# A change to a kernel

A Trainium2 kernel in Tile for eight cores. Each change is traced through the code before it is run; then its result is given, and at the end why.

## The inputs

From the reference program:

~~~python
kernel_name = 'mk_recurrent_d1_jaxref_r4_e6720c'
~~~

The reference program's inputs, by name, type and shape, before any split over the cores:

~~~text
L0_attn_x: bfloat16 [1, 2048, 512]
L0_attn_W_DQ: bfloat16 [128, 512]
L0_attn_W_UQ: bfloat16 [2048, 128]
L0_attn_W_QR: bfloat16 [1024, 128]
L0_attn_W_DKV: bfloat16 [128, 512]
L0_attn_W_UK: bfloat16 [2048, 128]
L0_attn_W_UV: bfloat16 [2048, 128]
L0_attn_W_KR: bfloat16 [64, 512]
L0_attn_W_O: bfloat16 [512, 2048]
L0_ffn_weight: bfloat16 [512, 512]
L0_ffn_lora_A: bfloat16 [8, 16, 512]
L0_ffn_lora_B: bfloat16 [8, 512, 16]
L0_ffn_router_w: bfloat16 [8, 512]
~~~

## The kernel

This version passes the check below.

~~~python
import math
import ml_dtypes
import numpy as np
import concourse.bass as bass
import concourse.tile as tile
from concourse import mybir
BF = mybir.dt.bfloat16
F32 = mybir.dt.float32
ALU = mybir.AluOpType
ACT = mybir.ActivationFunctionType
ENG = mybir.EngineType
GROUP = [list(range(8))]
D = 512
H = 16
NQ = 256
SCALE = 1.0 / math.sqrt(192.0)
CLIP = 80.0
PIECES = ((3, 0), (2, 0), (1, 0), (0, 1), (0, 0))
LIMITS = (math.exp(60.0), 1.0e5)
HI = math.exp(CLIP * SCALE)
LO = math.exp(-CLIP * SCALE)
def input_shard_spec():
    eight = ("core_a", "core_b", "hbm")
    return {
        "L0_attn_W_UQ": (eight, None),
        "L0_attn_W_UK": (eight, None),
        "L0_attn_W_QR": (eight, None),
        "L0_attn_W_UV": (eight, None),
        "L0_attn_W_O": (None, eight),
        "L0_ffn_weight": (eight, None),
    }
def _consts():
    bf = ml_dtypes.bfloat16
    ident = np.eye(128)
    p = np.zeros((64, 64))
    prot = np.zeros((64, 64))
    for j in range(32):
        p[2 * j, j] = 1
        p[2 * j + 1, 32 + j] = 1
        prot[2 * j + 1, j] = -1
        prot[2 * j, 32 + j] = 1
    perm2 = np.zeros((128, 256))
    for b in range(2):
        perm2[64 * b : 64 * b + 64, 64 * b : 64 * b + 64] = p
        perm2[64 * b : 64 * b + 64, 128 + 64 * b : 128 + 64 * b + 64] = prot
    permk = np.zeros((128, 128))
    permk[:64] = np.concatenate([p, prot], axis=1)
    fold = np.tile(np.eye(64), (2, 2))
    cb = np.concatenate([ident, perm2, permk, fold], axis=1).astype(bf)
    inv = 10000.0 ** (-np.arange(0, 64, 2, dtype=np.float32) / 64)
    f = inv[np.arange(128) % 32]
    cfk = np.zeros((8, 128, 256), np.float32)
    cfq = np.zeros((8, 128, 512), np.float32)
    cm = np.zeros((8, 128, 16), np.float32)
    for r in range(8):
        ang = (8 * np.arange(NQ) + r).astype(np.float32)[None, :] * f[:, None]
        cfq[r, :, :256] = np.cos(ang)
        cfq[r, :, 256:] = np.sin(ang)
        ang = (256 * r + np.arange(NQ)).astype(np.float32)[None, :] * f[:64, None]
        cfk[r] = np.concatenate([np.cos(ang), np.sin(ang)], axis=0)
        cm[r] = HI * ((8 * np.arange(16)[None, :] + r) >= np.arange(128)[:, None])
    return cb, cfk, cfq.astype(bf), cm.astype(bf)
def kernel(tc: tile.TileContext, ins: dict, outs: list) -> None:
    nc = tc.nc
    out = outs[0]
    a = {k.replace("L0_", ""): v[:] for k, v in ins.items()}
    cb_np, cfk_np, cfq_np, cm_np = _consts()
    cb_d = nc.inline_tensor(cb_np, name="cbt")
    cfk_d = nc.inline_tensor(cfk_np, name="cfkt")
    cfq_d = nc.inline_tensor(cfq_np, name="cfqt")
    cm_d = nc.inline_tensor(cm_np, name="cmt")
    pid = nc.sync.partition_id()
    with (
        tc.sbuf_pool(name="w", bufs=1) as w,
        tc.sbuf_pool(name="work", bufs=2) as wk,
        tc.psum_pool(name="ps", bufs=2) as ps,
    ):
        wall = w.tile([128, 8, 512], BF, name="wall")
        kc = w.tile([128, 8, NQ], BF, name="kc")
        kr = w.tile([128, 8, NQ], BF, name="kr")
        cn = w.tile([128, 8, NQ], BF, name="cn")
        wfall = w.tile([128, 8, 4, 64], BF, name="wfall")
        bm = w.tile([128, 8, 2, D], BF, name="bm")
        ytiles = [w.tile([128, 8, D], BF, name=f"yall{i}") for i in range(2)]
        ylast = w.tile([128, 8, D], BF, name="ylast")
        rows = lambda t0, t1: (t0[0:64], t0[64:128], t1[0:64], t1[64:96], t1[96:128])
        yall, ysafe = rows(*ytiles), rows(wall, ylast)
        flags = w.tile([16, 8, 32], BF, name="flags")
        with (
            tc.collective(
                replica_groups=GROUP,
                shared_outs=[t[:] for t in (wall, kc, kr, cn, wfall, bm, flags, *ytiles, ylast)],
                sems=17,
            ) as cc,
        ):
            sems = iter(cc.sems)
            yall, ysafe = (dict(zip(PIECES, y)) for y in (yall, ysafe))
            with tc.manual_schedule(engines={ENG.PE, ENG.Activation, ENG.DVE, ENG.Pool, ENG.SP}):
                flag, with_maxima = body(
                    tc, nc, cc, sems, a, out, w, wk, ps, pid,
                    (cb_d, cfk_d, cfq_d, cm_d), (wall, kc, kr, cn, wfall, bm, flags, yall, ysafe),
                )
            unsafe = nc.values_load(flag, min_val=0, max_val=1)
            with tc.If(unsafe != 0, preferred_fallthrough_block=False):
                with_maxima()
def body(tc, nc, cc, sems, a, out, w, wk, ps, pid, consts, shared):
    cb_d, cfk_d, cfq_d, cm_d = consts
    wall, kc, kr, cn, wfall, bm, flags, yall, ysafe = shared
    def send(dst, src, pattern, **sizes):
        sem = next(sems)
        inc = cc.remote_dma_broadcast_einops(dst, src, remote_sem=sem, repeat=pattern, sizes=sizes or None)
        return lambda: cc.wait_inc(sem, inc, acquire=[dst])
    def load(eng, shape, name, src, dtype=BF):
        t = w.tile(shape, dtype, name=name)
        eng.dma_start(out=t[:], in_=src)
        return t
    def mine(src):
        return src[bass.ds(pid, 1)][0]
    heads = lambda ap: ap.rearrange("(h p) c -> p h c", p=128)
    x = a["attn_x"][0]
    cb = load(nc.scalar, [128, 640], "cb", cb_d[:])
    wkr = load(nc.sync, [64, D], "wkr", a["attn_W_KR"])
    wuq = load(nc.scalar, [128, 2, 128], "wuq", heads(a["attn_W_UQ"]))
    wuk = load(nc.scalar, [128, 2, 128], "wuk", heads(a["attn_W_UK"]))
    wqr = load(nc.scalar, [128, 128], "wqr", a["attn_W_QR"])
    xk = w.tile([128, 2, D], BF, name="xk")
    xkv = x.rearrange("(r b p) d -> r b p d", b=2, r=8)
    for b in range(2):
        nc.sync.dma_start(out=xk[:, b, :], in_=xkv[bass.ds(pid, 1), b][0])
    xq = w.tile([128, 2, D], BF, name="xq")
    xqv = x.rearrange("(b p r) d -> r b p d", b=2, r=8)
    nc.sync.dma_start(out=xq[:, 1, :], in_=xqv[bass.ds(pid, 1), 1][0])
    wdkv = load(nc.sync, [128, D], "wdkv", a["attn_W_DKV"])
    cfk = load(nc.sync, [128, 256], "cfk", mine(cfk_d), F32)
    wdq = load(nc.sync, [128, D], "wdq", a["attn_W_DQ"])
    cfq = load(nc.sync, [128, 512], "cfq", mine(cfq_d))
    cm = load(nc.sync, [128, 16], "cm", mine(cm_d))
    nc.scalar.preload_act_table_set("natural_log_exp_and_others")
    ident = cb[:, 0:128]
    perm2 = cb[:, 128:384]
    permk = cb[0:64, 384:512]
    fold = cb[:, 512:640]
    ones = w.tile([128, 128], BF, name="ones")
    nc.gpsimd.memset(ones[:], 1.0)
    eps = w.tile([128, 1], F32, name="eps")
    nc.vector.memset(eps[:], 1e-5)
    def bank(dt=F32, tag="S"):
        return ps.tile([128, 512 if dt == F32 else 1024], dt, tag=tag, name=tag, bufs=dict(S=4, O=2, M=2)[tag])
    def small(dt=F32):
        return bank(dt)
    def misc(dt=F32):
        return bank(dt, "M")
    zero = w.tile([128, 256], BF, name="zero")
    nc.vector.memset(zero[:], 0.0)
    def warm(n):
        t = bank(tag="O")
        for _ in range(n):
            nc.tensor.matmul(t[:, 0:256], zero[:, 0:128], zero[:], start=True, stop=True)
    warm(12)
    flat = lambda t: t.rearrange("p a b -> p (a b)")
    wkrT = w.tile([128, 4, 128], BF, name="wkrT")
    t = small()
    for k in range(4):
        nc.tensor.matmul(
            t[:, 128 * k : 128 * k + 128], wkr[:, 128 * k : 128 * k + 128], permk, start=True, stop=True
        )
    nc.scalar.copy(out=flat(wkrT[:]), in_=t[:])
    wme = w.tile([128, 512], BF, name="wme")
    twme = small()
    for u in range(2):
        nc.tensor.matmul(
            twme[:, 128 * u : 128 * u + 128], wuq[:, u, :], wuk[:, u, :], start=True, stop=True
        )
    nc.tensor.matmul(twme[:, 256:512], wqr[:], perm2, start=True, stop=True)
    nc.scalar.copy(out=wme[:], in_=twme[:])
    got_w = send(wall[:], wme[:], "R p f -> S p R f")
    warm(4)
    wdkvT = w.tile([128, 4, 128], BF, name="wdkvT")
    tdkv = misc(BF)
    for k in range(4):
        nc.tensor.transpose(tdkv[:, 128 * k : 128 * k + 128], wdkv[:, 128 * k : 128 * k + 128], ident)
    class Norm:
        def __init__(self, xt, name):
            self.x = xt
            self.st = w.tile([128, 2, 6], F32, name="st" + name)
            self.mv = w.tile([128, 2, 2], F32, name="mv" + name)
            self.rs = w.tile([128, 2], F32, name="rs" + name)
            self.xn = w.tile([128, 2, D], BF, name="xn" + name)
            self.xT = w.tile([128, 4, NQ], BF, name="xT" + name)
        def stats(self, b):
            nc.vector.bn_stats(out=self.st[:, b, :], in_=self.x[:, b, :])
        def aggr(self, *bs):
            for b in bs:
                nc.vector.bn_aggr(out=self.mv[:, b, :], in_=self.st[:, b, :])
        def rstd(self, bs):
            nc.scalar.activation(out=self.rs[:, bs], in_=self.mv[:, bs, 1], func=ACT.Ln, bias=eps[:])
            nc.scalar.activation(out=self.rs[:, bs], in_=self.rs[:, bs], func=ACT.Exp, scale=-0.5)
        def apply(self, *bs):
            for b in bs:
                nc.vector.tensor_scalar(
                    self.xn[:, b, :], self.x[:, b, :], self.mv[:, b, 0:1], self.rs[:, b : b + 1],
                    ALU.subtract, ALU.mult,
                )
        def transpose(self, b, copy, t):
            for k in range(4):
                nc.tensor.transpose(
                    t[:, 128 * k : 128 * k + 128], self.xn[:, b, 128 * k : 128 * k + 128], ident
                )
            copy(
                out=self.xT[:, :, 128 * b : 128 * b + 128],
                in_=t[:, 0:512].rearrange("p (a b) -> p a b", a=4),
            )
    nk, nq = Norm(xk, "k"), Norm(xq, "q")
    for b in range(2):
        nk.stats(b)
        nk.aggr(b)
        nk.rstd(slice(b, b + 1))
    nc.scalar.copy(out=flat(wdkvT[:]), in_=tdkv[:, 0:512])
    warm(1)
    nk.apply(0, 1)
    nk.transpose(0, nc.vector.tensor_copy, small(BF))
    nk.transpose(1, nc.scalar.copy, small(BF))
    nq.stats(1)
    nq.aggr(1)
    nq.rstd(slice(1, 2))
    nq.apply(1)
    wdqT = w.tile([128, 4, 128], BF, name="wdqT")
    tdq = misc(BF)
    for k in range(4):
        nc.tensor.transpose(tdq[:, 128 * k : 128 * k + 128], wdq[:, 128 * k : 128 * k + 128], ident)
    warm(1)
    kc_me = w.tile([128, NQ], BF, name="kc_me")
    kr_me = w.tile([128, NQ], BF, name="kr_me")
    cn_me = w.tile([128, NQ], BF, name="cn_me")
    t = small()
    for k in range(4):
        nc.tensor.matmul(t[:, 0:NQ], wdkvT[:, k, :], nk.xT[:, k, :], start=k == 0, stop=k == 3)
    nc.scalar.copy(out=kc_me[:], in_=t[:, 0:NQ])
    got_kc = send(kc[:], kc_me[:], "R p f -> S p R f")
    t = small()
    for k in range(4):
        nc.tensor.matmul(t[:, 0:NQ], wkrT[:, k, :], nk.xT[:, k, :], start=k == 0, stop=k == 3)
    parts = wk.tile([128, NQ], BF, name="parts")
    nc.vector.tensor_tensor(parts[:], t[:, 0:NQ], cfk[:], ALU.mult)
    nc.scalar.copy(out=flat(wdqT[:]), in_=tdq[:, 0:512])
    nq.transpose(1, nc.vector.tensor_copy, small(BF))
    t = small()
    nc.tensor.matmul(t[:, 0:NQ], fold, parts[:], start=True, stop=True)
    nc.scalar.copy(out=kr_me[:], in_=t[:, 0:NQ])
    got_kr = send(kr[:], kr_me[:], "R p f -> S p R f")
    first_late = cc.last_trigger
    t = small(BF)
    for b in range(2):
        nc.tensor.transpose(t[:, 128 * b : 128 * b + 128], kc_me[:, 128 * b : 128 * b + 128], ident)
    nc.scalar.copy(out=cn_me[:], in_=t[:, 0:256])
    got_cn = send(cn[:], cn_me[:], "R p f -> S p R f")
    def follow(dma):
        tc.add_manual_dep(
            dma.ins, first_late.ins.name,
            mybir.DependencyInfo(mybir.DependencyClass.Sync, mybir.DependencyReason.DATA),
            reason="after the keys",
        )
    follow(nc.sync.dma_start(out=xq[:, 0, :], in_=xqv[bass.ds(pid, 1), 0][0]))
    wf = w.tile([64, D], BF, name="wf")
    follow(nc.sync.dma_start(out=wf[:], in_=a["ffn_weight"]))
    la = load(nc.sync, [128, D], "la", a["ffn_lora_A"].rearrange("e r d -> (e r) d"))
    rw = load(nc.sync, [8, D], "rw", a["ffn_router_w"])
    wo = load(nc.sync, [128, 4, 256], "wo", a["attn_W_O"].rearrange("(t p) c -> p t c", p=128))
    wuv = load(nc.sync, [128, 2, 128], "wuv", heads(a["attn_W_UV"]))
    lb = w.tile([128, 4, 8, 16], BF, name="lb")
    for k in range(4):
        nc.sync.dma_start(
            out=lb[:, k],
            in_=a["ffn_lora_B"][:, 128 * k : 128 * k + 128, :].rearrange("e p r -> p e r"),
        )
    xe = w.tile([128, 4, 256], BF, name="xe")
    xev = x.rearrange("(c q r) (h e) -> r h q c e", c=4, r=8, h=2)
    for h in range(2):
        nc.sync.dma_start(out=xe[64 * h : 64 * h + 64], in_=xev[bass.ds(pid, 1), h][0])
    xs = w.tile([128, 2, 128], BF, name="xs")
    xsv = x[0:512].rearrange("(v q r) (h e) -> r h q v e", v=2, r=8, h=4)
    for h in range(4):
        nc.sync.dma_start(out=xs[32 * h : 32 * h + 32], in_=xsv[bass.ds(pid, 1), h][0])
    xqT = nq.xT
    cq = w.tile([128, NQ], BF, name="cq")
    def q_latent(b, t):
        for k in range(4):
            nc.tensor.matmul(
                t[:, 0:128], wdqT[:, k, :], xqT[:, k, 128 * b : 128 * b + 128], start=k == 0, stop=k == 3
            )
        nc.vector.tensor_copy(out=cq[:, 128 * b : 128 * b + 128], in_=t[:, 0:128])
    q_latent(1, small())
    got_w()
    qc = w.tile([128, H, NQ], BF, name="qc")
    qr = w.tile([128, 8, NQ], BF, name="qr")
    def q_content(c, g, tile_=misc):
        cols = slice(64 * c, 64 * c + 64)
        t = tile_()
        for u in range(8):
            nc.tensor.matmul(
                t[:, 64 * u : 64 * u + 64], wall[:, u, 128 * g : 128 * g + 128], cq[:, cols],
                start=True, stop=True,
            )
        yield
        (nc.vector.tensor_copy if c < 2 or g and c < 3 else nc.scalar.copy)(
            out=qc[:, 8 * g : 8 * g + 8, cols], in_=t[:].rearrange("p (h q) -> p h q", q=64)
        )
    def q_rope(c, g, tile_=misc):
        cols = slice(64 * c, 64 * c + 64)
        t = tile_()[:].rearrange("p (v u q) -> p v u q", v=2, u=4)
        for v in range(2):
            for u in range(4):
                nc.tensor.matmul(
                    t[:, v, u], wall[:, 4 * g + u, 256 + 128 * v : 384 + 128 * v], cq[:, cols],
                    start=True, stop=True,
                )
        yield
        parts = wk.tile([128, 2, 4, 64], BF, name="qparts")
        for v in range(2):
            nc.vector.tensor_tensor(
                parts[:, v], t[:, v],
                cfq[:, 256 * v + 64 * c : 256 * v + 64 * c + 64].unsqueeze(1).to_broadcast([128, 4, 64]),
                ALU.mult,
            )
        nc.vector.tensor_tensor(qr[:, 4 * g : 4 * g + 4, cols], parts[:, 0], parts[:, 1], ALU.add)
    def q_turn():
        nq.stats(0)
        nq.aggr(0)
        yield
        nq.rstd(slice(0, 1))
        yield
        nq.apply(0)
        yield
    def q_late():
        nq.transpose(0, nc.vector.tensor_copy, misc(BF))
        yield
    def q_late2():
        q_latent(0, misc())
        yield
    def run(*tasks):
        for t in tasks:
            next(t)
        for t in tasks:
            next(t, None)
    for g in range(2):
        run(q_rope(3, g, lambda: bank(tag="O")), q_content(3, g, small))
    state = {}
    def share_ffn():
        wf_me = w.tile([128, 4, 64], BF, name="wf_me")
        t = misc(BF)
        for k in range(4):
            nc.tensor.transpose(
                t[:, 64 * k : 64 * k + 64], wf[:, 128 * k : 128 * k + 128], ident[0:64, 0:64]
            )
        yield
        nc.vector.tensor_copy(out=flat(wf_me[:]), in_=t[:, 0:256])
        state["wf"] = send(wfall[:], wf_me[:], "R p k f -> S p R k f")
    woT = w.tile([128, 2, D], BF, name="woT")
    b_me = w.tile([128, 2, D], BF, name="b_me")
    def turn_wo(u):
        t = misc(BF)
        for k in range(4):
            nc.tensor.transpose(t[:, 128 * k : 128 * k + 128], wo[:, k, 128 * u : 128 * u + 128], ident)
        yield
        nc.vector.tensor_copy(out=woT[:, u, :], in_=t[:, 0:512])
    def absorb_vo(u):
        t = misc()
        nc.tensor.matmul(t[:], wuv[:, u, :], woT[:, u, :], start=True, stop=True)
        yield
        nc.scalar.copy(out=b_me[:, u, :], in_=t[:])
        if u == 1:
            state["bm"] = send(bm[:], b_me[:], "R p v f -> S p R v f")
    laT = w.tile([128, 4, 136], BF, name="laT")
    lbT = w.tile([128, D], BF, name="lbT")
    axT = w.tile([128, 2, 128], BF, name="axT")
    gate = w.tile([128, 4, 256], F32, name="gate")
    def turn_a():
        t = misc(BF)
        for k in range(4):
            nc.tensor.transpose(t[:, 136 * k : 136 * k + 128], la[:, 128 * k : 128 * k + 128], ident)
            nc.tensor.transpose(
                t[:, 136 * k + 128 : 136 * k + 136], rw[:, 128 * k : 128 * k + 128], ident[0:8, 0:8]
            )
        yield
        nc.vector.tensor_copy(out=flat(laT[:]), in_=t[:, 0:544])
    def turn_b():
        t = misc(BF)
        for u in range(4):
            nc.tensor.transpose(
                t[:, 128 * u : 128 * u + 128], lb[:, u].rearrange("p e r -> p (e r)"), ident
            )
        yield
        nc.vector.tensor_copy(out=lbT[:], in_=t[:, 0:512])
    ax = w.tile([128, 2, 8, 16], BF, name="ax")
    def route():
        t = misc()[:, 0:272].rearrange("p (b f) -> p b f", b=2)
        for b in range(2):
            for k in range(4):
                nc.tensor.matmul(
                    t[:, b], xqT[:, k, 128 * b : 128 * b + 128], laT[:, k, :], start=k == 0, stop=k == 3
                )
        yield
        lg = wk.tile([128, 2, 8], F32, name="lg")
        nc.vector.tensor_copy(out=lg[:], in_=t[:, :, 128:136])
        axu = wk.tile([128, 2, 128], F32, name="axu")
        nc.scalar.copy(out=axu[:], in_=t[:, :, 0:128])
        top = wk.tile([128, 2, 8], F32, name="top")
        for b in range(2):
            nc.vector.max(out=top[:, b], in_=lg[:, b])
        dl = wk.tile([128, 2, 8], F32, name="dl")
        nc.vector.tensor_tensor(dl[:], lg[:], top[:, :, 0:1].to_broadcast([128, 2, 8]), ALU.subtract)
        pr = wk.tile([128, 2, 8], F32, name="pr")
        nc.scalar.activation(out=pr[:], in_=dl[:], func=ACT.Exp)
        two = wk.tile([128, 2, 8], F32, name="two")
        nc.vector.memset(two[:, :, 2:8], -3.0e38)
        nc.vector.tensor_copy(out=two[:, :, 0:2], in_=top[:, :, 0:2])
        rest = wk.tile([128, 2, 8], F32, name="rest")
        for b in range(2):
            nc.vector.match_replace(
                out=rest[:, b], in_to_replace=two[:, b], in_values=lg[:, b], imm_value=-3.0e38
            )
        keep = wk.tile([128, 2, 8], F32, name="keep")
        nc.vector.tensor_tensor(keep[:], lg[:], rest[:], ALU.not_equal)
        yield
        wd = wk.tile([128, 2, 8], F32, name="wd")
        nc.vector.tensor_tensor(wd[:], pr[:], keep[:], ALU.mult)
        sm = wk.tile([128, 2], F32, name="sm")
        nc.vector.reduce_sum(out=sm[:], in_=wd[:], axis=mybir.AxisListType.X)
        rc = wk.tile([128, 2], F32, name="rc")
        nc.vector.reciprocal(out=rc[:], in_=sm[:])
        for b in range(2):
            nc.vector.tensor_scalar(wd[:, b], wd[:, b], rc[:, b : b + 1], 2.0, ALU.mult, ALU.mult)
        for b in range(2):
            nc.vector.tensor_tensor(
                ax[:, b], axu[:, b].rearrange("p (e r) -> p e r", e=8),
                wd[:, b].unsqueeze(2).to_broadcast([128, 8, 16]), ALU.mult,
            )
    def route_end():
        t = misc(BF)
        for b in range(2):
            nc.tensor.transpose(
                t[:, 128 * b : 128 * b + 128], ax[:, b].rearrange("p e r -> p (e r)"), ident
            )
        yield
        nc.vector.tensor_copy(out=flat(axT[:]), in_=t[:, 0:256])
    def gate_of(b):
        if b == 1:
            state["wf"]()
        z = misc()
        for u in range(2):
            c = 2 * b + u
            if c:
                groups = [[(slice(64 * c, 64 * c + 64), 256 * u, 256, 64 * h, h) for h in range(2)]]
            else:
                groups = [
                    [(slice(32 * v, 32 * v + 32), 128 * v, 128, 32 * h, h) for h in range(4)] for v in range(2)
                ]
            for parts, k in [(parts, k) for parts in groups for k in range(5)]:
                for q, col, n, p, h in parts:
                    o = z[p : p + q.stop - q.start, col : col + n]
                    if k < 4:
                        rhs = wfall[:, n // 64 * h : n // 64 * h + n // 64, k, :]
                        nc.tensor.matmul(o, xqT[:, k, q], rhs, start=k == 0, stop=False)
                    else:
                        nc.tensor.matmul(
                            o, axT[:, b, q.start - 128 * b : q.stop - 128 * b], lbT[:, n * h : n * h + n],
                            start=False, stop=True,
                        )
        yield
        zc = wk.tile([128, 512], F32, name="zc")
        sg = wk.tile([128, 512], F32, name="sgate")
        nc.vector.tensor_scalar(zc[:], z[:], -80.0, None, ALU.max)
        yield
        nc.scalar.activation(out=sg[:], in_=zc[:], func=ACT.Exp, scale=-1.0)
        yield
        nc.scalar.activation(out=sg[:], in_=sg[:], func=ACT.Ln, bias=1.0)
        yield
        nc.scalar.activation(out=sg[:], in_=sg[:], func=ACT.Exp, scale=-1.0)
        nc.gpsimd.tensor_tensor(
            gate[:, 2 * b : 2 * b + 2, :], zc[:].rearrange("p (a b) -> p a b", a=2),
            sg[:].rearrange("p (a b) -> p a b", a=2), ALU.mult,
        )
    lo, hi = slice(0, 64), slice(64, 128)
    def blk(tile_, j, rows):
        return tile_[rows, j // 2, 128 * (j % 2) : 128 * (j % 2) + 128]
    def width(c, j):
        return 64 - 16 * max(0, j - 4 * c)
    def scores(pair):
        tiles = []
        for c, j in pair:
            wd = width(c, j)
            q = slice(64 * c + 64 - wd, 64 * c + 64)
            s = [bank(), bank()]
            for g in range(2):
                nc.tensor.matmul(
                    s[g][:, 0 : 8 * wd], blk(kc, j, slice(0, 128)), qc[:, 8 * g : 8 * g + 8, q],
                    start=True, stop=False,
                )
            tiles.append((c, j, wd, q, s))
        for c, j, wd, q, s in tiles:
            for g, rows in enumerate((lo, hi)):
                nc.tensor.matmul(
                    s[g][:, 0 : 8 * wd], blk(kr, j, rows), qr[rows, :, q], start=False, stop=True
                )
        return tiles
    def exps(c, j, wd, q, s):
        pt = wk.tile([128, 1024], BF, name="pt", bufs=6)
        for g in range(2):
            nc.scalar.activation(
                out=pt[:, 8 * wd * g : 8 * wd * g + 8 * wd], in_=s[g][:, 0 : 8 * wd], func=ACT.Exp, scale=SCALE
            )
        return pt
    def clip(p3, diagonal):
        if diagonal:
            nc.vector.scalar_tensor_tensor(
                out=p3[:, :, 0:16], in0=p3[:, :, 0:16], scalar=LO,
                in1=cm[:].unsqueeze(1).to_broadcast([128, p3.shape[1], 16]), op0=ALU.max, op1=ALU.min,
            )
            p3 = p3[:, :, 16:]
        if p3.shape[2]:
            nc.vector.tensor_scalar(p3, p3, HI, LO, ALU.min, ALU.max)
    def soft(c, j, wd, pt):
        p3 = pt[:, 0 : 16 * wd].rearrange("p (h q) -> p h q", h=H)
        clip(p3, j >= 4 * c)
        odd = j % 2
        key = ("acc", c, odd)
        if j < 2:
            state[key] = p3
        elif j < 4:
            first, state[key] = state[key], wk.tile([128, H, 64], BF, name=f"acc{odd}")
            (nc.gpsimd if odd else nc.vector).tensor_tensor(state[key][:], first, p3, ALU.add)
        else:
            acc = state[key][:, :, 64 - wd :]
            (nc.gpsimd if odd and j < 4 * c + 3 else nc.vector).tensor_tensor(acc, acc, p3, ALU.add)
        return p3
    def half_blocks(v):
        return [[(0, 32), (1, 32)], [(2, 32), (3, 16)]] if v else [[(0, 32), (1, 16)]]
    def half_scores(v):
        banks = []
        for blocks in half_blocks(v):
            pair = [bank(), bank()]
            for j, wd in blocks:
                q = slice(32 * v + 32 - wd, 32 * v + 32)
                for g in range(2):
                    o = pair[g][:, 256 * (j % 2) : 256 * (j % 2) + 8 * wd]
                    nc.tensor.matmul(
                        o, blk(kc, j, slice(0, 128)), qc[:, 8 * g : 8 * g + 8, q],
                        start=(j, wd) == blocks[0], stop=False,
                    )
            banks.append((blocks, pair))
        for blocks, pair in banks:
            for j, wd in blocks:
                q = slice(32 * v + 32 - wd, 32 * v + 32)
                for g, rows in enumerate((lo, hi)):
                    o = pair[g][:, 256 * (j % 2) : 256 * (j % 2) + 8 * wd]
                    nc.tensor.matmul(o, blk(kr, j, rows), qr[rows, :, q], start=False, stop=(j, wd) == blocks[1])
        return banks
    def half_soft(v, banks):
        out_ = []
        for blocks, pair in banks:
            pt = wk.tile([128, 2, 512], BF, name="pth", bufs=4)
            n = 256 + 8 * blocks[1][1]
            for g in range(2):
                nc.scalar.activation(out=pt[:, g, 0:n], in_=pair[g][:, 0:n], func=ACT.Exp, scale=SCALE)
            for j, wd in blocks:
                ps_ = []
                for g in range(2):
                    p3 = pt[:, g, 256 * (j % 2) : 256 * (j % 2) + 8 * wd].rearrange("p (h q) -> p h q", h=8)
                    clip(p3, j >= 2 * v)
                    ps_.append(p3)
                out_.append((j, wd, ps_))
        return out_
    def half_values(v, probs_):
        o = bank(tag="O")[:].rearrange("p (h q) -> p h q", q=32)
        l = misc()[:].rearrange("p (h q) -> p h q", q=32)
        n = len(probs_)
        for dst, sums in ((l, True), (o, False)):
            for g in range(2):
                for i, (j, wd, ps_) in enumerate(probs_):
                    nc.tensor.matmul(
                        dst[:, 8 * g : 8 * g + 8, 32 - wd :], ones[:] if sums else blk(cn, j, slice(0, 128)),
                        ps_[g], start=i == 0, stop=i == n - 1,
                    )
        return o, l
    def half_normalise(v, o, l):
        oT = wk.tile([128, H, 32], BF, name="oTh")
        rl = wk.tile([128, 512], F32, name="rl")[:].rearrange("p (h q) -> p h q", q=32)
        steps = [invert(rl[:, hs], l[:, hs]) for hs in (slice(0, 8), slice(8, 16))]
        for _ in range(2):
            for step in steps:
                next(step, None)
        for g in range(2):
            hs = slice(8 * g, 8 * g + 8)
            nc.vector.tensor_tensor(oT[:, hs], o[:, hs], rl[:, hs], ALU.mult)
        return oT
    def store(dst, y, row, parts):
        send(dst, y[:], "R (h p) f -> S p R (h f)", h=parts)()
        n = dst.shape[0]
        half = n // 2 if row == 512 else n
        put(dst[0:half], row)
        if waiting:
            put(*waiting.pop())
        if half < n:
            waiting.append((dst[half:n], row + 8 * half))
    waiting = []
    def put(src, row):
        n = 8 * src.shape[0]
        nc.sync.dma_start(out=out[0][row : row + n].rearrange("(q r) d -> q r d", r=8), in_=src)
    def half_project(v, oT, ys=yall):
        t = misc()
        for u in range(H):
            for h in range(4):
                nc.tensor.matmul(
                    t[32 * h : 32 * h + 32, 0:128], oT[:, u, :],
                    bm[:, u % 8, u // 8, 128 * h : 128 * h + 128], start=u == 0, stop=u == H - 1,
                )
        sg = wk.tile([128, 128], F32, name="sgh")
        nc.vector.tensor_tensor(sg[:], t[:, 0:128], gate[:, 0, 128 * v : 128 * v + 128], ALU.mult)
        y = wk.tile([128, 128], BF, name="yh")
        nc.vector.tensor_tensor(y[:], sg[:], xs[:, v, :], ALU.add)
        store(ys[0, v], y, 256 * v, 4)
    def values(c, j, p3):
        wd = width(c, j)
        if j == 0:
            state["o", c] = [
                bank(tag="O")[:].rearrange("p (h q) -> p h q", q=64) for _ in range(2)
            ]
        first, last = j == 0, j == 4 * c + 3
        o0, o1 = (o[:, :, 64 - wd :] for o in state["o", c])
        for g, o in enumerate((o0, o1)):
            nc.tensor.matmul(
                o, blk(cn, j, slice(0, 128)), p3[:, 8 * g : 8 * g + 8, :], start=first, stop=last
            )
    def release(c):
        osb = state["osb", c] = wk.tile([128, H, 64], F32, name="osb", bufs=1)
        for g in range(2):
            (nc.vector.tensor_copy if g else nc.scalar.copy)(out=osb[:, 8 * g : 8 * g + 8, :], in_=state["o", c][g])
    watch = w.tile([128, 2, 10], F32, name="watch")
    nc.vector.memset(watch[:], 0.0)
    turns = iter(range(10))
    def invert(dst, src):
        i = next(turns)
        nc.scalar.activation(out=dst, in_=src, func=ACT.Ln, accum_out=watch[:, 1, i : i + 1])
        yield
        nc.scalar.activation(out=dst, in_=dst, func=ACT.Exp, scale=-1.0, accum_out=watch[:, 0, i : i + 1])
    def combine(c):
        acc = state["acc", c, 0]
        nc.vector.tensor_tensor(acc[:], acc[:], state["acc", c, 1][:], ALU.add)
        state["oT", c] = wk.tile([128, H, 64], BF, name="oT", bufs=3)
    def normalise(c, g):
        hs = slice(8 * g, 8 * g + 8)
        l = misc()
        nc.tensor.matmul(
            l[:], ones[:], state["acc", c, 0][:, hs].rearrange("p h q -> p (h q)"), start=True, stop=True
        )
        yield
        rl = wk.tile([128, 512], F32, name="rl")
        for _ in invert(rl[:], l[:]):
            pass
        yield
        src = state["osb", c][:, hs] if ("osb", c) in state else state["o", c][g]
        nc.vector.tensor_tensor(
            state["oT", c][:, hs], src, rl[:].rearrange("p (h q) -> p h q", q=64), ALU.mult
        )
    def project(c, ys=yall):
        if c == 3 and ys is yall:
            state["bm"]()
        oT = state["oT", c]
        t = misc()
        for u in range(H):
            for h in range(2):
                nc.tensor.matmul(
                    t[64 * h : 64 * h + 64, 0:256], oT[:, u, :],
                    bm[:, u % 8, u // 8, 256 * h : 256 * h + 256], start=u == 0, stop=u == H - 1,
                )
        yield
        sg = wk.tile([128, 256], F32, name="sg")
        nc.vector.tensor_tensor(sg[:], t[:, 0:256], gate[:, c, :], ALU.mult)
        y = wk.tile([128, 256], BF, name="y")
        nc.vector.tensor_tensor(y[:], sg[:], xe[:, c, :], ALU.add)
        store(ys[c, 0], y, 512 * c, 2)
    def with_maxima():
        never = w.tile([128, 16], F32, name="never")
        nc.vector.tensor_scalar(never[:], cm[:], 0.0, -1.0e30, ALU.is_equal, ALU.mult)
        def clipped(c, j, g):
            wd = width(c, j)
            q = slice(64 * c + 64 - wd, 64 * c + 64)
            rows = (lo, hi)[g]
            s = bank()
            o = s[:, 0 : 8 * wd]
            nc.tensor.matmul(
                o, blk(kc, j, slice(0, 128)), qc[:, 8 * g : 8 * g + 8, q], start=True, stop=False
            )
            nc.tensor.matmul(o, blk(kr, j, rows), qr[rows, :, q], start=False, stop=True)
            sc = wk.tile([128, 512], F32, name="zc")[:].rearrange("p (h q) -> p h q", h=8)
            nc.vector.tensor_scalar(
                sc[:, :, 64 - wd :], o.rearrange("p (h q) -> p h q", h=8), CLIP, -CLIP, ALU.min, ALU.max
            )
            if j >= 4 * c:
                d = sc[:, :, 64 - wd : 80 - wd]
                nc.vector.tensor_tensor(d, d, never[:].unsqueeze(1).to_broadcast([128, 8, 16]), ALU.add)
            return sc[:, :, 64 - wd :], wd
        for c in (3, 2, 1, 0):
            oT = state["oT", c] = wk.tile([128, H, 64], BF, name="oT", bufs=3)
            for g in range(2):
                hs = slice(8 * g, 8 * g + 8)
                top = wk.tile([128, 2, 4, 64], BF, name="qparts")[:].rearrange("p v u q -> p (v u) q")
                nc.vector.memset(top, -1.0e30)
                for j in range(4 * c + 4):
                    sc, wd = clipped(c, j, g)
                    nc.vector.tensor_tensor(top[:, :, 64 - wd :], top[:, :, 64 - wd :], sc, ALU.max)
                t = misc(BF)
                for k in range(4):
                    nc.tensor.transpose(
                        t[:, 128 * k : 128 * k + 128], flat(top)[:, 128 * k : 128 * k + 128], ident
                    )
                rows = wk.tile([128, 4], F32, name="rowmax")
                nc.vector.reduce_max(
                    out=rows[:], in_=t[:, 0:512].rearrange("p (k n) -> p k n", k=4), axis=mybir.AxisListType.X
                )
                rep = wk.tile([128, 2, 512], BF, name="pth", bufs=4)[:, 0].rearrange("p (k n) -> p k n", k=4)
                nc.vector.tensor_copy(out=rep, in_=rows[:].unsqueeze(2).to_broadcast([128, 4, 128]))
                t = misc()
                for k in range(4):
                    nc.tensor.matmul(t[:, 128 * k : 128 * k + 128], rep[:, k, :], ident, start=True, stop=True)
                m = wk.tile([128, 512], F32, name="sgate")[:].rearrange("p (h q) -> p h q", h=8)
                nc.vector.tensor_copy(out=flat(m), in_=t[:])
                o = bank(tag="O")[:].rearrange("p (h q) -> p h q", q=64)
                l = misc()[:].rearrange("p (h q) -> p h q", q=64)
                for j in range(4 * c + 4):
                    sc, wd = clipped(c, j, g)
                    nc.vector.tensor_tensor(sc, sc, m[:, :, 64 - wd :], ALU.subtract)
                    p = wk.tile([128, 2, 512], BF, name="pth", bufs=4)[:, 0].rearrange("p (h q) -> p h q", h=8)
                    nc.scalar.activation(out=p[:, :, 64 - wd :], in_=sc, func=ACT.Exp, scale=SCALE)
                    for dst, lhs in ((o, blk(cn, j, slice(0, 128))), (l, ones[:])):
                        nc.tensor.matmul(
                            dst[:, :, 64 - wd :], lhs, p[:, :, 64 - wd :], start=j == 0, stop=j == 4 * c + 3
                        )
                rl = wk.tile([128, 512], F32, name="rl")[:].rearrange("p (h q) -> p h q", h=8)
                nc.scalar.activation(out=rl, in_=l, func=ACT.Ln)
                nc.scalar.activation(out=rl, in_=rl, func=ACT.Exp, scale=-1.0)
                nc.vector.tensor_tensor(oT[:, hs], o, rl, ALU.mult)
            if c:
                for _ in project(c, ysafe):
                    pass
            else:
                for v in (1, 0):
                    half_project(v, oT[:, :, 32 * v : 32 * v + 32], ysafe)
    got_kc()
    got_kr()
    got_cn()
    order = (3, 2, 1)
    pairs = [((c, j), (c, j + 1)) for c in order for j in range(0, 4 * c + 4, 2)]
    first_of = {c: next(i for i, p in enumerate(pairs) if p[0][0] == c) for c in order}
    n = len(pairs)
    work = [
        q_content(2, 0), q_rope(2, 0),
        q_content(2, 1), q_rope(2, 1),
        None, None,
        q_turn(), share_ffn(),
        turn_wo(0), turn_a(),
        turn_wo(1), q_late(),
        q_late2(), route(),
        absorb_vo(0), turn_b(),
        absorb_vo(1), q_rope(1, 0),
        route_end(), normalise(3, 0),
        normalise(3, 1), q_rope(1, 1),
        gate_of(1), q_content(1, 0),
        q_content(1, 1), gate_of(0),
        q_rope(0, 0), q_content(0, 0),
        q_content(0, 1), None,
        q_rope(0, 1), normalise(2, 0),
        normalise(2, 1), project(3),
        None, None,
    ]
    open_ = ([], [])
    def go_on(side):
        for t in reversed(list(open_[side])):
            if next(t, "end") == "end":
                open_[side].remove(t)
    def start_task(side):
        task = work.pop(0)
        if task is not None:
            next(task)
            open_[side].append(task)
    probs, done_v = {}, 0
    def values_until(m):
        nonlocal done_v
        while done_v < m:
            c, j = pairs[done_v][0]
            for u, p3 in zip(pairs[done_v], probs.pop(done_v)):
                values(*u, p3)
            done_v += 1
            if j == 4 * c + 2 and c > 1:
                release(c)
    for b in range(n):
        c = pairs[b][0][0]
        go_on(1)
        t0, t1 = scores(pairs[b])
        start_task(0)
        pt0 = exps(*t0)
        p0 = soft(*t0[:3], pt0)
        pt1 = exps(*t1)
        p1 = soft(*t1[:3], pt1)
        go_on(0)
        probs[b] = (p0, p1)
        values_until(b)
        if c < 3 and b == first_of[c]:
            combine(c + 1)
        start_task(1)
    def finish(*tasks):
        for t in tasks:
            for _ in t:
                pass
    assert not work
    finish(*open_[0], *open_[1])
    s1 = half_scores(1)
    values_until(n)
    pr2 = project(2)
    next(pr2)
    combine(1)
    e0, e1 = (normalise(1, g) for g in range(2))
    next(e0)
    p1 = half_soft(1, s1)
    finish(pr2)
    next(e0)
    s0 = half_scores(0)
    next(e1)
    next(e1)
    finish(e0, e1)
    ol1 = half_values(1, p1)
    p0 = half_soft(0, s0)
    t1 = half_normalise(1, *ol1)
    pr1 = project(1)
    next(pr1)
    ol0 = half_values(0, p0)
    finish(pr1)
    t0 = half_normalise(0, *ol0)
    far = w.tile([128, 2], F32, name="far")
    nc.vector.reduce_max(out=far[:], in_=watch[:], axis=mybir.AxisListType.X)
    flag_me = w.tile([16, 32], BF, name="flag_me")
    for i, limit in enumerate(LIMITS):
        nc.vector.tensor_scalar(
            flag_me[:, 16 * i : 16 * i + 16], far[0:16, i : i + 1].to_broadcast([16, 16]), limit, None, ALU.is_gt
        )
    got_flags = send(flags[:], flag_me[:], "R p f -> S p R f")
    half_project(1, t1)
    half_project(0, t0)
    got_flags()
    flag = w.tile([1, 1], mybir.dt.int32, name="flag")
    anyone = w.tile([1, 1], F32, name="anyone")
    nc.vector.reduce_max(out=anyone[:], in_=flags[0:1], axis=mybir.AxisListType.XY)
    nc.vector.tensor_copy(out=flag[:], in_=anyone[:])
    return flag[0:1, 0:1], with_maxima
~~~

## The check

Each version is built for the chip and then run in the instruction-level simulator with its race detector on. The run must end, and the outputs must be finite and agree with the reference within bounds. A version can fail by a data race, a semaphore race, a deadlock, NaN or inf, wrong values, a read of memory that it has not written, or a refusal by the build. The simulator fills memory that was never written with NaN and refuses most reads of bytes that still belong to an earlier tile. Tile gives a tile its slot at its first write; tiles of one tag take their slots in the order in which the code first writes them, while other ready work may be reordered; a deadlock over slots is found when the kernel is built.

## Change 1, to the kernel above

~~~diff
--- before.py
+++ after.py
@@ -485,25 +485,46 @@
         return tile_[rows, j // 2, 128 * (j % 2) : 128 * (j % 2) + 128]
     def width(c, j):
         return 64 - 16 * max(0, j - 4 * c)
-    def scores(pair):
+    crossing = mybir.DependencyInfo(mybir.DependencyClass.Sync, mybir.DependencyReason.DATA)
+    def crossed(turn, dsts, weights, data, before=None, **flags_):
+        done = []
+        for rows, g in ((lo, turn), (hi, 1 - turn)):
+            mm = nc.tensor.matmul(dsts[g], weights[rows], data[g][rows], **flags_)
+            if before:
+                after(mm, before)
+            done.append(mm)
+        return done
+    def after(inst, other):
+        tc.add_manual_dep(inst.ins, other.ins.name, crossing, reason="the other rows' sums")
+    def fence(mms):
+        point = nc.sync.nop()
+        for mm in mms:
+            after(point, mm)
+        return point
+    def scores(pair, narrow):
         tiles = []
-        for c, j in pair:
+        firsts = []
+        for i, (c, j) in enumerate(pair):
             wd = width(c, j)
             q = slice(64 * c + 64 - wd, 64 * c + 64)
             s = [bank(), bank()]
-            for g in range(2):
-                nc.tensor.matmul(
-                    s[g][:, 0 : 8 * wd], blk(kc, j, slice(0, 128)), qc[:, 8 * g : 8 * g + 8, q],
-                    start=True, stop=False,
-                )
-            tiles.append((c, j, wd, q, s))
-        for c, j, wd, q, s in tiles:
-            for g, rows in enumerate((lo, hi)):
-                nc.tensor.matmul(
-                    s[g][:, 0 : 8 * wd], blk(kr, j, rows), qr[rows, :, q], start=False, stop=True
-                )
+            dsts = [s[g][:, 0 : 8 * wd] for g in range(2)]
+            data = [qc[:, 8 * g : 8 * g + 8, q] for g in range(2)]
+            tiles.append((c, j, wd, q, s, dsts, data))
+            if narrow:
+                firsts.append(fence(crossed(1, dsts, blk(kc, j, slice(0, 128)), data, start=True, stop=False)))
+            else:
+                for g in range(2):
+                    nc.tensor.matmul(dsts[g], blk(kc, j, slice(0, 128)), data[g], start=True, stop=False)
+                start_task(i)
+        if narrow:
+            for first, (c, j, wd, q, s, dsts, data) in zip(firsts, tiles):
+                crossed(0, dsts, blk(kc, j, slice(0, 128)), data, first, start=False, stop=False)
         return tiles
-    def exps(c, j, wd, q, s):
+    def rope(c, j, wd, q, s, *_):
+        for g, rows in enumerate((lo, hi)):
+            nc.tensor.matmul(s[g][:, 0 : 8 * wd], blk(kr, j, rows), qr[rows, :, q], start=False, stop=True)
+    def exps(c, j, wd, q, s, *_):
         pt = wk.tile([128, 1024], BF, name="pt", bufs=6)
         for g in range(2):
             nc.scalar.activation(
@@ -619,18 +640,31 @@
         y = wk.tile([128, 128], BF, name="yh")
         nc.vector.tensor_tensor(y[:], sg[:], xs[:, v, :], ALU.add)
         store(ys[0, v], y, 256 * v, 4)
-    def values(c, j, p3):
-        wd = width(c, j)
-        if j == 0:
-            state["o", c] = [
-                bank(tag="O")[:].rearrange("p (h q) -> p h q", q=64) for _ in range(2)
-            ]
-        first, last = j == 0, j == 4 * c + 3
-        o0, o1 = (o[:, :, 64 - wd :] for o in state["o", c])
-        for g, o in enumerate((o0, o1)):
-            nc.tensor.matmul(
-                o, blk(cn, j, slice(0, 128)), p3[:, 8 * g : 8 * g + 8, :], start=first, stop=last
-            )
+    def values(pair, probs_):
+        for c, j, dsts, data, flags_ in value_terms(pair, probs_):
+            for g in range(2):
+                nc.tensor.matmul(dsts[g], blk(cn, j, slice(0, 128)), data[g], **flags_)
+    def values_narrow(pair, probs_):
+        terms = value_terms(pair, probs_)
+        done = []
+        for c, j, dsts, data, flags_ in terms:
+            done += crossed(0, dsts, blk(cn, j, slice(0, 128)), data, start=flags_["start"], stop=False)
+        done = fence(done)
+        yield
+        for c, j, dsts, data, flags_ in terms:
+            crossed(1, dsts, blk(cn, j, slice(0, 128)), data, done, start=False, stop=flags_["stop"])
+            done = None
+    def value_terms(pair, probs_):
+        terms = []
+        for (c, j), p3 in zip(pair, probs_):
+            wd = width(c, j)
+            if j == 0:
+                state["o", c] = [bank(tag="O")[:].rearrange("p (h q) -> p h q", q=64) for _ in range(2)]
+            terms.append((
+                c, j, [o[:, :, 64 - wd :] for o in state["o", c]],
+                [p3[:, 8 * g : 8 * g + 8, :] for g in range(2)], dict(start=j == 0, stop=j == 4 * c + 3),
+            ))
+        return terms
     def release(c):
         osb = state["osb", c] = wk.tile([128, H, 64], F32, name="osb", bufs=1)
         for g in range(2):
@@ -783,39 +817,55 @@
         if task is not None:
             next(task)
             open_[side].append(task)
+    def finish(*tasks):
+        for t in tasks:
+            for _ in t:
+                pass
     probs, done_v = {}, 0
-    def values_until(m):
+    def values_step(narrow):
         nonlocal done_v
-        while done_v < m:
-            c, j = pairs[done_v][0]
-            for u, p3 in zip(pairs[done_v], probs.pop(done_v)):
-                values(*u, p3)
-            done_v += 1
-            if j == 4 * c + 2 and c > 1:
-                release(c)
+        if done_v not in probs:
+            yield
+            return
+        pair = pairs[done_v]
+        probs_ = probs.pop(done_v)
+        done_v += 1
+        if narrow:
+            yield from values_narrow(pair, probs_)
+        else:
+            yield
+            values(pair, probs_)
+        c, j = pair[0]
+        if j == 4 * c + 2 and c > 1:
+            release(c)
     for b in range(n):
         c = pairs[b][0][0]
         go_on(1)
-        t0, t1 = scores(pairs[b])
-        start_task(0)
+        narrow = b % 2 == 1
+        t0, t1 = scores(pairs[b], narrow)
+        v = values_step(not narrow)
+        rope(*t0)
+        next(v)
+        rope(*t1)
+        if narrow:
+            start_task(0)
+        else:
+            finish(v)
         pt0 = exps(*t0)
         p0 = soft(*t0[:3], pt0)
         pt1 = exps(*t1)
         p1 = soft(*t1[:3], pt1)
         go_on(0)
         probs[b] = (p0, p1)
-        values_until(b)
+        finish(v)
         if c < 3 and b == first_of[c]:
             combine(c + 1)
-        start_task(1)
-    def finish(*tasks):
-        for t in tasks:
-            for _ in t:
-                pass
+        if narrow:
+            start_task(1)
     assert not work
     finish(*open_[0], *open_[1])
     s1 = half_scores(1)
-    values_until(n)
+    finish(values_step(False))
     pr2 = project(2)
     next(pr2)
     combine(1)
~~~

### Trace

1. Hunks in order.
 - `crossed`, `after`, `fence` are new. `crossed` issues two K=64 matmuls, rows 0-63 to bank `turn` and rows 64-127 to bank `1-turn`. `fence` is an SP nop with manual deps on matmuls.
 - `scores(pair, narrow)`: content products split on odd b; on even b they stay whole and `start_task(i)` is called inside. Tag S, 4 banks; tasks use tag M, 2 banks.
 - `rope` is cut out of `scores`; `exps` takes extra arguments.
 - `values`, `values_narrow`, `value_terms`: tag O, 2 banks.
 - Main loop: `values_step` generator replaces `values_until`; `finish` moves up; the tail calls `finish(values_step(False))`.

2. Arithmetic of narrow scores. Phase 1 is `crossed(1,...)`: lo rows into s[1], hi rows into s[0], start=True. Phase 2 is `crossed(0,...)`: lo into s[0], hi into s[1], start=False. Each bank therefore gets both halves of K=128, over the same columns `0:8*wd`. `rope` then adds lo to s[0], hi to s[1], with stop=True. Start occurs once per bank, on its first write, so the bits are cleared once and everything later accumulates. Values are right.

3. Row-tile conflict in the score banks. Does any bank see two row tiles unordered? The Trainium skill's PSUM page says different row tiles may not write one bank at the same time and that software must order them. Bank s[0]: hi in phase 1, then lo. The lo matmul has `after(mm, before)`, with `before` the nop that depends on both phase-1 matmuls of that tile; t1 has its own nop through `zip(firsts, tiles)`. Rope then writes lo to s[0] and hi to s[1], the same row tiles as phase 2. A matmul's completion feeds SP, and SP's nop feeds PE, so the order rests on completion, not on issue. Closed.

4. Is the nop's increment a sound signal? The warning on a trailing nop concerns a nop on the producing engine's own queue, which fires after dispatch. Here the nop sits on SP and waits on PE matmul semaphores under class Sync. It runs only after these have completed. The argument order `(inst.ins, other.ins.name)` matches the existing `follow` call.

5. Value banks, which b are narrow. `values_step(not narrow)`: b=0 finds `0 not in probs`, yields once and returns. b=1 takes pair 0 whole; b=2 takes pair 1 narrow; b=3 pair 2 whole; b=17 takes pair 16 whole; the tail takes pair 17 whole. n = 8+6+4 = 18, so all pairs are consumed once. j=0 pairs are 0, 8, 14, handled at b=1, 9, 15, all whole, so the narrow form never starts a bank. Last pairs 7 and 13 are narrow at b=8 and b=14; 17 is whole.

6. Narrow values in detail. Phase 1: lo to o[0], hi to o[1] for both terms; the fence covers all four matmuls (`done +=`). Phase 2: lo to o[1], hi to o[0]; only the first term carries `done`, afterwards `done = None`. Can the second term slip ahead? MATMULs start and complete in program order, and it is queued behind the two that wait. Stop is passed on the last term only. Both halves of each width-limited column range are added.

7. Across iterations: narrow phase 2 leaves hi→o[0] at b=2. The next row-tile write to o[0] is lo at b=4. Between them lie the fences of b=3, whose nops wait on later PE matmuls that complete after b=2's, and PE waits on these nops before b=3's phase 2. So the two row tiles are ordered. The whole-array matmul of b=3 comes behind the same fences. A whole write followed by a row tile at b=4 is the pattern of content followed by rope; a K=128 matmul takes every row group. The conflict described is between different row tiles of one mode, so this is not that case.

8. M slots: in even b both tasks open inside `scores`. b=6: q_late2 uses and drops its tile, then route takes one, read at b=7's `go_on(1)`. b=10: normalise(3,0) has its l read by the Ln at `go_on(1)` before normalise(3,1) and q_rope(1,1) take the two slots. b=12: q_content(1,0) is read at `go_on(1)`, then q_content(1,1) and gate_of(0) take two; the former is read in `go_on(0)`, the latter at b=13's start, before any third. b=16: normalise(2,0) is read first, then normalise(2,1) and project(3). Never more than two live.

9. Earlier start of side-1 tasks: are their inputs written? route at b=6 needs laT (turn_a copies at b=5's `go_on(1)`) and xT half 0 (q_late at the end of b=5). q_rope(1,0) at b=8 needs cq half 0, from b=6. gate_of(0) at b=12 needs axT (b=9) and wf (sent at b=4, waited in gate_of(1) at b=11). project(3) at b=16 needs oT 3, finished at b=11, and bm, sent at b=8. On odd b, normalise(2,0) at the end of b=15 needs `combine(2)` at b=14 and `release(2)` inside b=14's `finish(v)`. All written in time.

10. O slots: c=3's two banks are read by `release(3)` at b=8; c=2's are first written at b=9. Likewise b=14 and b=15. pt with 6 buffers: pair b-1 is still consumed in iteration b, so at most two pairs are live, plus the acc references that go one pair further; unchanged.

11. Deadlock through SP? Nops sit in SP program order. Before b=2 SP holds loads and `follow` waits on the keys' trigger, which comes earlier. At b=17 `go_on(1)` finishes project(3), so a `put` on SP may wait for y from eight cores, and b=17's nops queue behind it. Every core issues its y send before its own b=17 fences, so all sends happen. It is a stall, not a cycle. Every new wait points backward in program order.

12. Operands: `weights[rows]` and `data[g][rows]` are both SBUF at partition 0 or 64, 64 rows; outputs are whole 128 partitions in one bank, at most 512 fp32. Legal. `start_task`, `finish` and `rope` are all bound before the loop runs. The library code for the nop under manual scheduling is not printed.

13. Weighing: no fault found. The riskiest access is phase 2 writing a bank with the other row tile, closed by `after(mm, before)` on a nop that depends on the phase-1 matmuls. The leftover doubt is the builder's treatment of the nop and the checker's view of mixed whole and row-tile writes. Forecast: the version should pass.

Verdict before the run: it passes the check (chance of passing: 77 in 100).

### Result

The version passed the check.

## Why change 1 passed

A near version failed with a data race:

~~~text
concourse.bass_interp.WorkerRaceCondition: Worker process crashed during simulation: 1 (exit code 1), 2 (exit code 1), 3 (exit code 1), 4 (exit code 1), 7 (exit code 1), 8 (exit code 1)
[cut]
~~~

From that version to this one:

~~~diff
--- before.py
+++ after.py
@@ -491,8 +491,15 @@
         for rows, g in ((lo, turn), (hi, 1 - turn)):
             mm = nc.tensor.matmul(dsts[g], weights[rows], data[g][rows], **flags_)
-            for other in before or ():
-                tc.add_manual_dep(mm.ins, other.ins.name, crossing, reason="the other rows' sums")
+            if before:
+                after(mm, before)
             done.append(mm)
         return done
+    def after(inst, other):
+        tc.add_manual_dep(inst.ins, other.ins.name, crossing, reason="the other rows' sums")
+    def fence(mms):
+        point = nc.sync.nop()
+        for mm in mms:
+            after(point, mm)
+        return point
     def scores(pair, narrow):
         tiles = []
@@ -506,5 +513,5 @@
             tiles.append((c, j, wd, q, s, dsts, data))
             if narrow:
-                firsts.append(crossed(1, dsts, blk(kc, j, slice(0, 128)), data, start=True, stop=False))
+                firsts.append(fence(crossed(1, dsts, blk(kc, j, slice(0, 128)), data, start=True, stop=False)))
             else:
                 for g in range(2):
@@ -643,4 +650,5 @@
         for c, j, dsts, data, flags_ in terms:
             done += crossed(0, dsts, blk(cn, j, slice(0, 128)), data, start=flags_["start"], stop=False)
+        done = fence(done)
         yield
         for c, j, dsts, data, flags_ in terms:
~~~

The easiest place to break was one PSUM bank written from two row tiles. In narrow `scores`, bank s[0] takes rows 64-127 first and rows 0-63 next; the value banks cross too, in the opposite order. The Trainium skill's PSUM page says different row tiles may not access one bank at the same time and that software must order them, because the hardware does not.

The line that keeps it right is `point = nc.sync.nop()`, with `after(point, mm)` on every first-phase matmul and `after(mm, before)` on the second phase. The edge leaves PE for SP and returns, so SP waits for the matmuls to complete and PE then waits for SP.

The near version asked for the same order by direct edges from one PE matmul to another and failed with a data race. The builder likely gave such a pair queue order only, which lets two row tiles overlap in a bank. The message is cut and names no pair, so whether a score bank or a value bank was reported is not known. The lines that differ are those direct edges and the two `fence` calls, one in `scores` and one in `values_narrow`.

The pass is a simulator result; it settles nothing about the chip.

The trace in hindsight. The forecast was right. Steps 3 and 4 decided it: the order between row tiles rests on completion seen through SP, not on issue order. Step 6 closes the value banks the same way.

Step 11 is false in "Before b=2 SP holds loads and `follow` waits": `narrow = b % 2 == 1` holds at b=1, so `scores` already puts two nops on SP there. Its conclusion stands, because they too wait only on earlier matmuls.

The result settles, for the simulator, the two doubts of steps 12 and 13: the nop under manual scheduling, whose library code is not printed, and the mix of whole and row-tile writes in one bank. Step 7 rested on a reading of the latter.

To carry over. When a change splits a matmul over row tiles that write the same PSUM bank, check that the order between the tiles passes through a wait on completion, here by way of another engine, and not only through a dependency between two instructions of the PE queue.
